# A change to a kernel

A Trainium2 kernel in Tile. Each change is traced through the code before it is run; then its result is given, and at the end why.

## The inputs

From the reference program:

~~~python
kernel_name = 'mk_gnn_preln_d1_gnn_r8_57709c'
_drawn_inputs = setup_inputs
def setup_inputs(seed: int=0):
    np.random.seed(seed)
    _w = jnp.asarray
    def _rec_inputs():
        import jax
        import jax.numpy as jnp
        _gk = jax.random.key(seed)
        x = -0.0003713 + 1 * jax.random.normal(jax.random.fold_in(_gk, 1), (12500, 128), jnp.float32)
        src = jax.random.randint(jax.random.fold_in(_gk, 2), (200000,), 0, 12500, jnp.int32)
        dst = jax.random.randint(jax.random.fold_in(_gk, 3), (200000,), 0, 12500, jnp.int32)
        _o = jnp.argsort(dst, stable=True)
        src = src[_o]
        dst = dst[_o]
        return (x, src, dst)
    x, src, dst = _rec_inputs()
    def _L0_gnn_setup():
        import jax, jax.numpy as jnp
        import numpy as np
        N, E, D, H = (12500, 75000, 128, 512)
        key = jax.random.key(seed)
        ks = jax.random.split(key, 9)
        s = 0.05
        return {'z': jax.random.normal(ks[0], (N, D), dtype=jnp.float32), 'edge_index': jax.random.randint(ks[1], (2, E), 0, N, dtype=jnp.int64), 'Wg': jax.random.normal(ks[2], (D, D), dtype=jnp.float32) * s, 'Ws': jax.random.normal(ks[3], (D, D), dtype=jnp.float32) * s, 'bg': jnp.zeros((D,), dtype=jnp.float32), 'W1': jax.random.normal(ks[4], (D, H), dtype=jnp.float32) * s, 'b1': jnp.zeros((H,), dtype=jnp.float32), 'W2': jax.random.normal(ks[5], (H, H), dtype=jnp.float32) * s, 'b2': jnp.zeros((H,), dtype=jnp.float32), 'W3': jax.random.normal(ks[6], (H, D), dtype=jnp.float32) * s, 'b3': jnp.zeros((D,), dtype=jnp.float32)}
    _L0_gnn_all = _L0_gnn_setup()
    _L0_gnn_in = {k: v for k, v in _L0_gnn_all.items() if k in ('Wg', 'Ws', 'bg', 'W1', 'b1', 'W2', 'b2', 'W3', 'b3')}
    del _L0_gnn_all
    return {'x': x, 'src': src, 'dst': dst, 'L0_gnn_Wg': _L0_gnn_in['Wg'], 'L0_gnn_Ws': _L0_gnn_in['Ws'], 'L0_gnn_bg': _L0_gnn_in['bg'], 'L0_gnn_W1': _L0_gnn_in['W1'], 'L0_gnn_b1': _L0_gnn_in['b1'], 'L0_gnn_W2': _L0_gnn_in['W2'], 'L0_gnn_b2': _L0_gnn_in['b2'], 'L0_gnn_W3': _L0_gnn_in['W3'], 'L0_gnn_b3': _L0_gnn_in['b3']}
def setup_inputs(seed=0):
    import zlib
    import numpy as np
    out = dict(_drawn_inputs(seed))
    spreads = {'L0_gnn_bg': (0.0, 0.1),
     'L0_gnn_b1': (0.0, 0.1),
     'L0_gnn_b2': (0.0, 0.1),
     'L0_gnn_b3': (0.0, 0.1)}
    factors = {}
    for name, (base, spread) in spreads.items():
        noise = np.random.default_rng([zlib.crc32(name.encode()), seed]).standard_normal(out[name].shape)
        drawn = base * np.exp(spread * noise) if base else spread * noise
        out[name] = jnp.asarray(drawn.astype(out[name].dtype))
    for name, factor in factors.items():
        out[name] = (out[name] * factor).astype(out[name].dtype)
    return out
~~~

## The kernel

This version passes the check below. Parts that the changes do not touch are left out, as marked.

~~~python
from contextlib import ExitStack
import concourse.bass as bass
import concourse.tile as tile
from concourse import mybir
from concourse._compat import with_exitstack
F32 = mybir.dt.float32
BF16 = mybir.dt.bfloat16
I32 = mybir.dt.int32
U8 = mybir.dt.uint8
AF = mybir.ActivationFunctionType
ALU = mybir.AluOpType
AX = mybir.AxisListType
PSUM = bass.MemoryType.PSUM
P = 128
EPS = 1e-5
CPR = 16
BLK = 512
PIECE = 10
GRP = 8
NRAW = 10
RAW0 = 256
STEP = 112
AHEAD = 24
LATE = 28
LEAD = 16
QUICK = 1312
SPREAD = 8
EVERY = 4
AT = 3
SHARES = 22, 90, 94
FROM, UNTIL = 104, 1540
SBUFS = 4
MARGIN = 18
TOGETHER = 4
LOADS = 32, 16, 16
TAB_AT = 17728
WINDOWS = ((0, 144), (1496, 88), (1536, 56), (1552, 40))
W_RAW = 160
W = 24
W_MAX = max(W_RAW, *(w for _, w in WINDOWS))
TILE_EVERY = 14
PAST = 255
MAY_BE_OFF = 240
SEEN = 656
TOLD = 14
EARLY = 3
NCOPY = 4
GPIECE = 16
GAHEAD = 3
def windowed(ctx, tc, x, src, dst, Wg, Ws, bg, W1, b1, W2, b2, W3, b3, out, flag):
    nc = tc.nc
    N, D = x.shape
    (E,) = src.shape
    H = W1.shape[1]
    HM = H // P
    NT = -(-N // P)
    NP = NT * P
    ROW = CPR * P
    NROW = -(-E // ROW)
    FULL = E // ROW
    REST = E - FULL * ROW
    NCH = -(-E // P)
    LAST = E - (NCH - 1) * P
    NCOL = NROW * CPR
# ... lines 65 to 68 left out
    def raw(c):
        return RAW0 <= c < RAW1 and (c - RAW0) % STEP < GRP
    def first(w, span=per):
        return (span - w) // 2
    def window(c):
        if raw(c):
            return per * (c - c % GRP) + first(W_RAW, per * GRP), W_RAW
        w = [w for c0, w in WINDOWS if c0 <= c][-1]
        return per * c + first(w), w
    each = E // N
    spans = [(first(W_RAW, per * GRP) - per * GRP, W_RAW + per * GRP), *((first(w) - per, w + per) for _, w in WINDOWS)]
    off = max(max(-f, f + w) for f, w in spans)
    ahead_of = P + MAY_BE_OFF
    past_end = P * (each + 1) + SEEN
    pad_dst = 2 * N // (PAST + 1) * (PAST + 1) + PAST
    assert each * N == E and pad_dst >= 2 * N - PAST and 0 < NT * P - N < P
    under, over = off + -(-ahead_of // each), off + -(-(SEEN - MAY_BE_OFF) // each)
    assert off + max(under, over) <= PAST
    assert all(under <= n <= N - over or n % (PAST + 1) != PAST for n in range(N))
    lanes = ([], [], [])
    slots = [c for c in range(AT, NCH, EVERY) if FROM <= c < UNTIL and not raw(c)]
    owed = [0.5 * n for n in SHARES] + [0.5 * (len(slots) - sum(SHARES))]
    for c in slots:
        owed = [o + n for o, n in zip(owed, [*SHARES, len(slots) - sum(SHARES)])]
        kind = max(range(4), key=lambda k: owed[k])
        owed[kind] -= len(slots)
        if kind < 3:
            lanes[kind].append(c)
    apart = sum(lanes, [])
    blocks, n = [], 0
    for w in [BLK] * (N // BLK - 1) + [BLK // 2] + [P] * 2 + [P - 16]:
        blocks.append((n, w))
        n += w
    blocks.append((n, N - n))
    assert 0 < N - n <= P
    dram = ctx.enter_context(tc.tile_pool(name="dram", bufs=1, space=bass.MemoryType.DRAM))
    const = ctx.enter_context(tc.tile_pool(name="const", bufs=1))
    raws = ctx.enter_context(tc.tile_pool(name="raws", bufs=1))
    rows_in = ctx.enter_context(tc.tile_pool(name="rows_in", bufs=AHEAD))
    rows_one = ctx.enter_context(tc.tile_pool(name="rows_one", bufs=SBUFS))
    ps_c = ctx.enter_context(tc.tile_pool(name="ps_c", bufs=1, space=PSUM))
    ps_a = ctx.enter_context(tc.tile_pool(name="ps_a", bufs=2, space=PSUM))
    ps_m = ctx.enter_context(tc.tile_pool(name="ps_m", bufs=3, space=PSUM))
    ps_b = ctx.enter_context(tc.tile_pool(name="ps_b", bufs=1, space=PSUM))
    ps_t = ctx.enter_context(tc.tile_pool(name="ps_t", bufs=1, space=PSUM))
    rsrc = const.tile([P, NRAW, GRP], I32, name="rsrc")
    rdst = const.tile([P, NRAW, GRP], I32, name="rdst")
# ... lines 116 to 119 left out
    setup = tc.tile_pool(name="setup", bufs=1)
    sp = setup.__enter__()
    jp = sp.tile([P, P], I32, name="jp")
    nc.gpsimd.iota(jp, pattern=[[1, P]], base=0, channel_multiplier=-1)
    lane_i = sp.tile([P, W_MAX], I32, name="lane_i")
    nc.gpsimd.iota(lane_i, pattern=[[1, W_MAX]], base=0, channel_multiplier=0)
    chunk_i = sp.tile([NROW, CPR], I32, name="chunk_i")
    nc.gpsimd.iota(chunk_i, pattern=[[1, CPR]], base=0, channel_multiplier=CPR)
    raw_i = sp.tile([P, NRAW], I32, name="raw_i")
    nc.gpsimd.iota(raw_i, pattern=[[per * STEP, NRAW]], base=window(RAW0)[0], channel_multiplier=0)
    raw_rows = []
    for g in range(NRAW):
        t = raws.tile([P, GRP, D], F32, name=f"raw{g}")
        for j in range(GRP):
# ... lines 134 to 136 left out
            )
        raw_rows.append(t)
    ident = const.tile([P, P], F32, name="ident")
    nc.vector.tensor_scalar(ident, jp, 0.0, None, op0=ALU.is_equal)
    eps = const.tile([P, 1], F32, name="eps")
    nc.vector.memset(eps, EPS)
    shared = ps_c.tile([P, BLK], F32, name="shared")
    lane = shared[:, :W_MAX]
    stats_raw = shared[:, BLK - 2 * NRAW * GRP :].rearrange("p (s c) -> p s c", s=2)
    assert W_MAX + 2 * NRAW * GRP <= BLK
    nc.vector.tensor_copy(lane, lane_i)
    def flat(t):
        return t.rearrange("p a b -> p (a b)")
    htab = dram.tile([NP, D], F32, name="htab")
    bytes_at = dram.tile([ahead_of + NROW * ROW + past_end], U8, name="bytes_at")
    tab = const.tile([P, NP], F32, name="tab")
    scol = const.tile([P, NCOL], I32, name="scol")
    ROWB = 4 * D
    places = [const.tile([NROW, CPR // EVERY, P], I32, name=f"place{i}") for i in range(2)]
    dloc = const.tile([P, NCOL], F32, name="dloc")
    OHS = 5
    oh_bufs = [const.tile([P, GRP, W], F32, name=f"oh{i}") for i in range(OHS)]
    near = const.tile([P, NRAW, GRP], F32, name="near")
    degs = const.tile([P, NT], F32, name="degs")
    found = const.tile([P, NT], F32, name="found")
    firsts = const.tile([NROW, CPR], F32, name="firsts")
    bases = const.tile([NROW, CPR], I32, name="bases")
    zeros = const.tile([P, P], BF16, name="zeros")
    nc.vector.memset(zeros, 0.0)
    begins = const.tile([1, NT], I32, name="begins")
    parity = const.tile([P, 2], F32, name="parity")
    for i in range(2):
        nc.vector.tensor_scalar(parity[:, i : i + 1], jp[:, :1], -1.0, float(i * P), op0=ALU.mult, op1=ALU.add)
    def spread(f, k):
        return f[:, :, None].to_broadcast([P, k, D])
    def centre(pool, xt, k, stats, bufs=2):
        nc.vector.tensor_reduce(stats[:, 0], xt, AX.X, ALU.add)
        nc.vector.scalar_tensor_tensor(xt, spread(stats[:, 0], k), -1.0 / D, xt, op0=ALU.mult, op1=ALU.add)
        sq = (pool.tile([P, PIECE, D], F32, name="sq") if bufs > 1 else pool.tile([P, GRP, W_RAW], F32, name="ohr", bufs=1)[:, :, :D])[:, :k]
        if bufs > 1:
            nc.scalar.activation(sq, xt, AF.Square)
        else:
            nc.vector.tensor_tensor(sq, xt, xt, op=ALU.mult)
        nc.vector.tensor_reduce(stats[:, 1], sq, AX.X, ALU.add)
    def factors(stats):
        nc.scalar.activation(stats[:, 1], stats[:, 1], AF.Sqrt, bias=eps, scale=1.0 / D)
        nc.vector.reciprocal(stats[:, 1], stats[:, 1])
    def scale(h, xt, k, stats):
        nc.vector.scalar_tensor_tensor(h, xt, 0.0, spread(stats[:, 1], k), op0=ALU.max, op1=ALU.mult)
    with tc.tile_pool(name="ln", bufs=2) as ln:
        def indices(name, a, pad, keep):
            r = sp.tile([NROW, ROW], I32, name="idx_raw")
# ... lines 189 to 201 left out
            else:
                r8 = sp.tile([NROW, ROW], U8, name="r8")
                nc.scalar.copy(r8, r.bitcast(U8).rearrange("r (e b) -> r e b", b=4)[:, :, 0])
                end = ahead_of + NROW * ROW
                nc.scalar.dma_start(bytes_at[ahead_of:end].rearrange("(r e) -> r e", e=ROW), r8)
                past = sp.tile([1, max(ahead_of, past_end)], U8, name="past")
# ... lines 208 to 210 left out
            rf = sp.tile([NROW, ROW], F32, name="idx_f")
            nc.vector.tensor_copy(rf, r)
            if name == "dst":
                by_chunk = rf.rearrange("r (q p) -> r q p", p=P)
                nc.vector.tensor_copy(firsts, by_chunk[:, :, 0])
                base = sp.tile([NROW, CPR], F32, name="base")
                nc.vector.tensor_tensor(base, firsts, lo, op=ALU.max)
                nc.vector.tensor_tensor(base, base, hi, op=ALU.min)
                nc.vector.tensor_copy(bases, base)
                nc.vector.tensor_tensor(
                    by_chunk, by_chunk, base[:, :, None].to_broadcast([NROW, CPR, P]), op=ALU.subtract
                )
            for q0 in range(0, CPR, 4):
                p = ps_m.tile([P, 4, P], F32, name="pm")
                for q in range(4):
                    nc.tensor.transpose(p[:, q, :NROW], rf[:, (q0 + q) * P : (q0 + q + 1) * P], ident[:NROW, :NROW])
                keep(q0, p[:, :, :NROW].rearrange("p q r -> p r q"))
        def by_row(t):
            return t.rearrange("p (r q) -> p r q", q=CPR)
        def keep_src(q0, p):
            nc.vector.tensor_copy(by_row(scol)[:, :, q0 : q0 + 4], p)
        def keep_dst(q0, p):
            nc.vector.tensor_copy(by_row(dloc)[:, :, q0 : q0 + 4], p)
        pieces = [(0, 4), (4, PIECE - 4)] + [(t, min(PIECE, NT - t)) for t in range(PIECE, NT, PIECE)]
        for i, (t0, k) in enumerate(pieces):
            xt = ln.tile([P, PIECE, D], F32, name="xt", bufs=3)
            whole = min(N - t0 * P, k * P) // P
            rest = min(N - t0 * P, k * P) - whole * P
            if rest:
                nc.vector.memset(xt[:, whole, :], 0.0)
            nc.sync.dma_start(xt[:, :whole, :], x[t0 * P : (t0 + whole) * P, :].rearrange("(t p) d -> p t d", p=P))
            if rest:
                nc.sync.dma_start(xt[:rest, whole, :], x[(t0 + whole) * P : N, :])
            if i == 1:
                indices("src", src, 0, keep_src)
            stats = ps_a.tile([P, BLK], F32, name="agg")[:, : 2 * k].rearrange("p (s t) -> p s t", s=2)
            xt = xt[:, :k]
            centre(ln, xt, k, stats)
            factors(stats)
            h = ln.tile([P, PIECE, D], F32, name="h", bufs=2)
            scale(h[:, :k], xt, k, stats)
            nc.sync.dma_start(htab[t0 * P : (t0 + k) * P, :].rearrange("(t p) d -> p t d", p=P), h[:, :k])
        number = sp.tile([NROW, CPR], F32, name="number")
        nc.vector.tensor_copy(number, chunk_i)
        lo, hi, more = (sp.tile([NROW, CPR], F32, name=n) for n in ("lo", "hi", "more"))
        w0 = WINDOWS[0][1]
        for t, off in ((lo, first(w0)), (hi, first(w0) + w0 - W)):
            nc.vector.tensor_scalar(t, number, float(per), float(off), op0=ALU.mult, op1=ALU.add)
        for (_, w0), (c0, w) in zip(WINDOWS, WINDOWS[1:]):
            for t, off in ((lo, first(w) - first(w0)), (hi, first(w) + w - first(w0) - w0)):
                nc.vector.tensor_scalar(more, number, float(c0), float(off), op0=ALU.is_ge, op1=ALU.mult)
                nc.vector.tensor_tensor(t, t, more, op=ALU.add)
        nc.vector.tensor_scalar(lo, lo, 0.0, None, op0=ALU.max)
        nc.vector.tensor_scalar(hi, hi, float(N - W), None, op0=ALU.min)
        indices("dst", dst, pad_dst, keep_dst)
        steps = dloc[:, RAW0:RAW1].rearrange("p (u k) -> p u k", k=STEP)
# ... lines 267 to 271 left out
    wg = const.tile([P, D], F32, name="wg")
    nc.scalar.dma_start(wg, Wg)
    ws = const.tile([P, D], F32, name="ws")
    nc.scalar.dma_start(ws, Ws)
    w1 = const.tile([P, H], F32, name="w1")
    nc.scalar.dma_start(w1, W1)
    w2 = const.tile([P, HM, H], F32, name="w2")
    nc.scalar.dma_start(w2, W2.rearrange("(k p) f -> p k f", p=P))
    w3 = const.tile([P, HM, D], F32, name="w3")
    nc.scalar.dma_start(w3, W3.rearrange("(k p) f -> p k f", p=P))
    bgc = const.tile([P, 1], F32, name="bgc")
    nc.scalar.dma_start(bgc, bg.rearrange("(p o) -> p o", o=1))
    b1c = const.tile([P, HM], F32, name="b1c")
    b2c = const.tile([P, HM], F32, name="b2c")
# ... lines 286 to 288 left out
    b3c = const.tile([P, 1], F32, name="b3c")
    nc.scalar.dma_start(b3c, b3.rearrange("(p o) -> p o", o=1))
    hbytes = htab.rearrange("n d -> (n d)").bitcast(U8)
    first_only = const.tile([P, 2], F32, name="first_only")
    nc.vector.memset(first_only[:, :1], 1.0)
    nc.vector.memset(first_only[:, 1:], 0.0)
    minus = const.tile([P, P], F32, name="minus")
    nc.vector.tensor_scalar(minus, ident, -1.0, None, op0=ALU.mult)
    ident_ones = const.tile([P, 1], F32, name="ident_ones")
    nc.vector.memset(ident_ones, 1.0)
    ed = ctx.enter_context(tc.tile_pool(name="ed", bufs=3))
    ml = ctx.enter_context(tc.tile_pool(name="ml", bufs=2))
    rows_t, ohs, acc = {}, {}, {}
    class pe:
        def matmul(*a, **k):
            tc.keep_in_program_order(nc.tensor.matmul(*a, **k))
        def transpose(*a, **k):
            tc.keep_in_program_order(nc.tensor.transpose(*a, **k))
    def sp_dma(*a):
        tc.keep_in_program_order(nc.sync.dma_start(*a))
    def gather(c):
        r = rows_in.tile([P, D], F32, name="rows")
        nc.gpsimd.indirect_dma_start(
            out=r, out_offset=None, in_=htab,
            in_offset=bass.IndirectOffsetOnAxis(ap=scol[:, c : c + 1], axis=0),
        )
        rows_t[c] = r
    def offsets(lane, c, p0):
        step, first_at = (4, TAB_AT) if lane else (ROWB, 0)
        r, q = divmod(c, CPR)
        kind = (mybir.EngineType.SP, mybir.EngineType.Activation, mybir.EngineType.DVE)[lane]
        loads, vs = nc.values_load_multi_w_load_instructions(
            places[min(lane, 1)][r : r + 1, q // EVERY, p0 : p0 + LOADS[lane]], engines=[kind], min_val=first_at,
            max_val=first_at + (N - 1) * step,
            skip_runtime_bounds_check_because="src holds rows of x, as the indirect DMAs take it to",
        )
        for ld in loads:
            if lane == 2 and last:
                tc.add_manual_dep(
# ... lines 328 to 330 left out
            tc.keep_in_program_order(ld)
        if lane:
            vs = [v.with_bounds(min_val=first_at, max_val=first_at + (N - 1) * step, guaranteed_mod_val=0, out_of_modulus=4) for v in vs]
        return enumerate(vs, p0)
    def row_loads(lane):
        for c in lanes[lane]:
            r = rows_one.tile([P, D], F32, name="srows")
            rows_t[c] = r
            rb = r.bitcast(U8)
            for p0 in range(0, P, LOADS[0]):
                for p, v in offsets(lane, c, p0):
                    sp_dma(rb[p : p + 1, :], hbytes[bass.ds(v, ROWB)].rearrange("(o b) -> o b", o=1))
                    if (p + 1) % TOGETHER == 0:
                        yield
    columns, last = {}, []
    def two(lane, c, p0):
        by_pair = columns[c].rearrange("p (t i) -> p i t", t=2)
        at_v = dict(offsets(lane, c, p0))
        for p in range(p0, p0 + LOADS[lane], 2):
            a, b = (tab[:, bass.ds((at_v[q] - TAB_AT) // 4, 1)] for q in (p, p + 1))
            yield p, by_pair[:, p // 2], a, b
    def column_copies():
        for c in lanes[1]:
            columns[c] = ed.tile([P, P], F32, name="cols1", bufs=3)
            for p0 in range(0, P, LOADS[1]):
                for p, to, *ab in two(1, c, p0):
                    for t, of in enumerate(ab):
                        tc.keep_in_program_order(nc.scalar.copy(to[:, t : t + 1], of))
                    if (p + 2) % TOGETHER == 0:
                        yield
    def column_pairs():
        for c in lanes[2]:
            columns[c] = ed.tile([P, P], F32, name="cols2", bufs=4)
            for p0 in range(0, P, LOADS[2]):
                for p, to, a, b in two(2, c, p0):
                    last[:] = [tc.keep_in_program_order(nc.vector.scalar_tensor_tensor(
                        to, first_only, a, b.to_broadcast([P, 2]), op0=ALU.mult, op1=ALU.add
                    ))]
                yield
    def turn(c):
        pt, both = ps_m.tile([P, 4, P], F32, name="pm"), columns.pop(c)
        if c in lanes[1]:
            pe.transpose(pt[:, 0, :], both, ident)
        else:
            pe.matmul(pt[:, 0, :], both, ident, start=True, stop=False, skip_group_check=True)
            pe.matmul(pt[: P // 2, 0, :], both[:, P // 2 :], minus, start=False, stop=True, skip_group_check=True)
        r = ed.tile([P, D], F32, name="turned", bufs=4)
        act.copy(r, pt[:, 0, :])
        rows_t[c] = r
    class act:
        def activation(*a, **k):
            tc.keep_in_program_order(nc.scalar.activation(*a, **k))
        def copy(*a):
            tc.keep_in_program_order(nc.scalar.copy(*a))
    def raw_stats(i):
        return stats_raw[:, :, i * GRP : (i + 1) * GRP]
    def raw_scaled(i):
        h = raw_rows[i]
        scale(h, h, GRP, raw_stats(i))
        for j in range(GRP):
            rows_t[RAW0 + i * STEP + j] = h[:, j]
    nearby, newest = {}, []
    def onehot(g):
        k = min(GRP, NCH - g * GRP)
        is_raw = raw(g * GRP)
        w = W_RAW if is_raw else W
        oh = ed.tile([P, GRP, W_RAW], F32, name="ohr", bufs=1) if is_raw else oh_bufs[g % OHS]
        newest[:] = [nc.vector.tensor_tensor(
            oh[:, :k, :w], lane[:, None, :w].to_broadcast([P, k, w]),
            dloc[:, g * GRP : g * GRP + k][:, :, None].to_broadcast([P, k, w]), op=ALU.is_equal,
        )]
        ohs[g] = oh
    def told_begins():
        less = flat(ed.tile([P, GRP, W_RAW], F32, name="ohr", bufs=1)).bitcast(U8)
        less = less[:NROW, : NT * CPR].rearrange("r (t q) -> r t q", q=CPR)
        nc.vector.scalar_tensor_tensor(
            less, firsts[:, None, :].to_broadcast([NROW, NT, CPR]), 1.0 / P,
            lane[:NROW, :NT, None].to_broadcast([NROW, NT, CPR]), op0=ALU.mult, op1=ALU.is_lt,
        )
        many = degs[:NROW, :]
        nc.vector.tensor_reduce(many, less, AX.X, ALU.add)
        p = flat(ps_m.tile([P, 4, P], F32, name="pm"))
        pe.matmul(p[:1, :NT], ident_ones[:NROW], many, start=True, stop=True)
        nc.vector.tensor_scalar(begins, p[:1, :NT], float(P), float(ahead_of - P - MAY_BE_OFF), op0=ALU.mult, op1=ALU.add)
    told = {}
    def seen(t):
        if t % TOLD == 0:
            u = min(t + TOLD, NT)
            loads, vs = nc.values_load_multi_w_load_instructions(
                begins[:1, t:u], engines=[mybir.EngineType.SP], min_val=0, max_val=NCH * P,
                skip_runtime_bounds_check_because="a count of chunks is at most the number of chunks",
            )
            for ld in loads:
                tc.keep_in_program_order(ld)
            told.update(enumerate(vs, t))
        w = ed.tile([P, SEEN], U8, name="nearby", bufs=4)
        at_v = bytes_at[bass.ds(told.pop(t), (P - 1) * each + SEEN)]
        sp_dma(w, bass.AP(tensor=at_v.tensor, offset=at_v.offset, ap=[[each, P], [1, SEEN]]))
        nearby[t] = w
    def tallied(t):
# ... lines 431 to 434 left out
        if newest:
            tc.add_manual_dep(
# ... lines 437 to 443 left out
    def checked():
# ... lines 445 to 448 left out
        ext = const.tile([P, 2, k], F32, name="ext")
# ... lines 450 to 457 left out
        worst = const.tile([P, 2], F32, name="worst")
# ... lines 459 to 461 left out
    def outside(worst):
        k = N - (NT - 1) * P
        nc.vector.tensor_reduce(worst[:, 1:], found[:, : NT - 1], AX.X, ALU.add)
        nc.vector.tensor_tensor(worst[:k, 1:], worst[:k, 1:], found[:k, NT - 1 :], op=ALU.add)
        p = flat(ps_m.tile([P, 4, P], F32, name="pm"))
        pe.matmul(p[:1, :2], ident_ones, worst, start=True, stop=True)
        missed = const.tile([1, 1], F32, name="missed")
        nc.vector.tensor_scalar(missed, p[:1, 1:2], float(E), None, op0=ALU.not_equal)
        nc.vector.tensor_tensor(flag, p[:1, :1], missed, op=ALU.max)
# ... lines 471 to 477 left out
    def count(b):
        n, m = blocks[b]
        t0, t1 = n // P, -(-(n + m) // P)
        dg = flat(ps_m.tile([P, 4, P], F32, name="pm"))
        for t in range(t0, t1):
            pe.transpose(dg[:, (t - t0) * P : (t - t0 + 1) * P], degs[:, t : t + 1].to_broadcast([P, P]), ident)
        rd = ml.tile([P, BLK], F32, name="rd", bufs=2)
        nc.vector.tensor_copy(rd[:, :m], dg[:, n - t0 * P : n - t0 * P + m])
        rds[b] = rd
    across = [[c for c in reach[b] if c in reach[b + 1]] for b in range(len(blocks) - 1)] + [[]]
    inside = [[c for c in cs if c not in across[b] and (b == 0 or c not in across[b - 1])] for b, cs in enumerate(reach)]
    assert all(sum(c in cs for cs in across + inside) == 1 for c in range(NCH))
    edge = {}
    def edge_span(b):
        spans = [window(c) for c in across[b]]
        return min(lo for lo, _ in spans), max(lo + w for lo, w in spans)
    places_of = {}
    def place(c, a0, a1):
        if raw(c):
            lo, w = window(c)
            return slice(max(lo, a0), min(lo + w, a1)), slice(max(lo, a0) - lo, min(lo + w, a1) - lo)
        if c not in places_of:
            r, q = divmod(c, CPR)
# ... lines 501 to 505 left out
            for ld in loads:
                tc.keep_in_program_order(ld)
            places_of.update(enumerate(vs, c))
        lo, w = window(c)
        most = min(lo + w, a1) - W
        at_v = places_of.pop(c).with_bounds(min_val=min(max(lo, a0), most), max_val=most)
        return bass.ds(at_v, W), slice(0, W)
    def moved(s, by):
        if isinstance(s, slice):
            return slice(s.start - by, s.stop - by)
        return bass.ds(s.start - by, W)
    def cleared(pool, name, w):
        t = pool.tile([P, BLK], F32, name=name)
        pe.matmul(
            t[:, :w], zeros, zeros[:, :1].to_broadcast([P, w]), start=True, stop=False, skip_group_check=True
        )
        return t
    def add(c):
        rows, oh = rows_t.pop(c), ohs[c // GRP][:, c % GRP]
        b = min(b for b, cs in enumerate(reach) if c in cs)
        n, m = blocks[b]
        if c in across[b]:
# ... lines 528 to 530 left out
            to, of = place(c, e0, e1)
            pe.matmul(
                edge[b][:, moved(to, e0)], rows, oh[:, of], start=False, stop=(c == across[b][-1]), skip_group_check=True
            )
            if c == across[b][-1]:
                sums = ed.tile([P, 288], F32, name="sums", bufs=4)
                act.copy(sums[:, : e1 - e0], edge.pop(b)[:, : e1 - e0])
                edges[b] = sums
            return
        if b not in acc:
            acc[b] = cleared(ps_a, "agg", m)
        to, of = place(c, n, n + m)
        pe.matmul(
            acc[b][:, moved(to, n)], rows, oh[:, of], start=False, stop=(c == inside[b][-1]), skip_group_check=True
        )
    edges = {}
    def merged(b, mT):
        n, m = blocks[b]
        rd = rds.pop(b)
        parts = []
        if inside[b]:
            spans = [window(c) for c in inside[b]]
            parts.append((max(min(lo for lo, _ in spans), n), min(max(lo + w for lo, w in spans), n + m), acc[b], n))
        for e in (b - 1, b):
            if e >= 0 and across[e]:
                e0, e1 = edge_span(e)
                parts.append((max(e0, n), min(e1, n + m), edges[e], e0))
        cuts = sorted({a for a0, a1, _, _ in parts for a in (a0, a1)})
        for a0, a1 in zip(cuts, cuts[1:]):
            over = [t[:, a0 - o : a1 - o] for p0, p1, t, o in parts if p0 <= a0 and a1 <= p1]
            out = mT[:, a0 - n : a1 - n]
            s = over[0]
            for t in over[1:]:
                nc.vector.tensor_tensor(out, s, t, op=ALU.add)
                s = out
            nc.vector.tensor_tensor(out, s, rd[:, a0 - n : a1 - n], op=ALU.mult)
    owns, xss, stores = {}, {}, []
    def own(s):
        n0 = s * BLK
        k = -(-min(BLK, N - n0) // P)
        hb = ml.tile([P, BLK // P, D], F32, name="xb")
        sp_dma(hb[:, :k], htab[n0 : n0 + k * P, :].rearrange("(t p) d -> p t d", p=P))
        owns[s] = hb
    def own_turned(s):
        k = -(-min(BLK, N - s * BLK) // P)
        hb = owns.pop(s)
        pt = ps_t.tile([P, BLK // P, P], F32, name="pt")
        for t in range(k):
            pe.transpose(pt[:, t, :], hb[:, t, :], ident)
        act.copy(tab[:, s * BLK : s * BLK + k * P], pt[:, :k, :].rearrange("p t n -> p (t n)"))
    def own_part(b):
        n0, n = blocks[b]
        whole = n // P
        if n == BLK:
            xb = ml.tile([P, BLK // P, D], F32, name="xb")
        else:
            xb = ml.tile([P, -(-n // P), D], F32, name=f"xs{b}", bufs=1)
        if whole:
            sp_dma(xb[:, :whole, :], x[n0 : n0 + whole * P, :].rearrange("(t p) d -> p t d", p=P))
        if n > whole * P:
            sp_dma(xb[: n - whole * P, whole, :], x[n0 + whole * P : n0 + n, :])
        xss[b] = xb
    mTs, h0s, h1s, h2s, h3s = {}, {}, {}, {}, {}
    def costs(b):
        n = blocks[b][1]
        return n, 4 * (n / 2400 + 0.003), 0.5 + n / 1200
    def wide(b):
        return (P, 2) if blocks[b][1] <= P else (BLK, 1)
    def mean(b):
        n, mm, hop = costs(b)
        yield 0, 0
        size, bufs = wide(b)
        mTs[b] = ml.tile([P, size], F32, name=f"mT_{size}", bufs=bufs)
        merged(b, mTs[b])
    def part0(b):
        n, mm, hop = costs(b)
        n0 = blocks[b][0]
        yield mm, 0
        p0 = flat(ps_m.tile([P, 4, P], F32, name="pm"))
        pe.matmul(p0[:, :n], ws, tab[:, n0 : n0 + n], start=True, stop=False)
        yield mm, n / 90
        pe.matmul(p0[:, :n], wg, mTs.pop(b)[:, :n], start=False, stop=True)
        size, bufs = wide(b)
        h0s[b] = ml.tile([P, size], F32, name=f"h0_{size}", bufs=bufs)
        act.activation(h0s[b][:, :n], p0[:, :n], AF.Relu, bias=bgc)
    def part1(b, spread):
        n, mm, hop = costs(b)
        size, bufs = wide(b)
        h0, h1s[b] = h0s.pop(b), ml.tile([P, HM, size], F32, name=f"h1_{size}", bufs=bufs)
        for m in range(HM):
            if spread and m > 1:
                yield 0, 0
            yield mm, hop if m == 0 else 0
            p1 = flat(ps_m.tile([P, 4, P], F32, name="pm"))
            pe.matmul(p1[:, :n], w1[:, m * P : (m + 1) * P], h0[:, :n], start=True, stop=True)
            act.activation(h1s[b][:, m, :n], p1[:, :n], AF.Tanh, bias=b1c[:, m : m + 1])
    def part2(b):
        n, mm, hop = costs(b)
        size, bufs = wide(b)
        if n == BLK:
            own_part(b)
        h1, h2s[b] = h1s.pop(b), ml.tile([P, HM, size], F32, name=f"h2_{size}", bufs=bufs)
        for m in range(HM):
            p2 = flat(ps_m.tile([P, 4, P], F32, name="pm"))
            for kk in range(HM):
                yield mm, hop if m == 0 and kk == HM - 1 else 0
                pe.matmul(
                    p2[:, :n], w2[:, kk, m * P : (m + 1) * P], h1[:, kk, :n], start=(kk == 0), stop=(kk == HM - 1)
                )
            act.activation(h2s[b][:, m, :n], p2[:, :n], AF.Tanh, bias=b2c[:, m : m + 1])
    def part3(b):
        n, mm, hop = costs(b)
        h2 = h2s.pop(b)
        p3 = flat(ps_m.tile([P, 4, P], F32, name="pm"))
        for kk in range(HM):
            yield mm, hop if kk == HM - 1 else 0
            pe.matmul(p3[:, :n], w3[:, kk, :], h2[:, kk, :n], start=(kk == 0), stop=(kk == HM - 1))
        size, bufs = wide(b)
        h3s[b] = ml.tile([P, size], F32, name=f"h3_{size}", bufs=bufs)
        act.activation(h3s[b][:, :n], p3[:, :n], AF.Identity, bias=b3c)
    def part4(b):
        n0, (n, mm, hop) = blocks[b][0], costs(b)
        k, whole = -(-n // P), n // P
        rest = n - whole * P
        xb, h3 = xss.pop(b), h3s.pop(b)
        yield k * 0.225, hop
        po = ps_t.tile([P, BLK // P, P], F32, name="pt")
        for t in range(k):
            r = min(P, n - t * P)
            pe.transpose(po[:r, t, :], h3[:, t * P : t * P + r], ident)
        o = ml.tile([P, BLK // P, D], F32, name="o")
        if whole:
            nc.vector.tensor_tensor(o[:, :whole], po[:, :whole], xb[:, :whole], op=ALU.add)
            stores.append((at, out[n0 : n0 + whole * P, :].rearrange("(t p) d -> p t d", p=P), o[:, :whole, :]))
        if rest:
            nc.vector.tensor_tensor(o[:rest, whole], po[:rest, whole], xb[:rest, whole], op=ALU.add)
            stores.append((at, out[n0 + whole * P : n0 + n, :], o[:rest, whole, :]))
    def one_by_one(*parts):
        for part in parts:
            yield from part()
    def layers(b, prev, older):
        part = lambda f, *a: lambda: f(*a)
        of = lambda block, *parts: [] if block is None else [part(f, block) for f in parts]
        if reach[b][-1] + LEAD < QUICK:
            return one_by_one(
                part(mean, b), *of(older, part3), part(part0, b), *of(prev, part2), *of(older, part4),
                part(part1, b, True),
            )
        return one_by_one(
            *of(older, part3), *of(prev, part2), *of(older, part4), *of(prev, part3, part4),
            part(mean, b), part(part0, b), part(part1, b, False), *of(b, part2, part3, part4),
        )
    order = [c for c in range(NCH) if not raw(c) and c not in apart]
    def load_times(lane):
        use = [sum(o < c for o in order) for c in lanes[lane]]
        if not use:
            return
        step = (use[-1] - use[0]) // max(1, len(use) - 1)
        use = [max(FROM - 46 + MARGIN, use[0] - step), *use] if lane else [use[0] - step * k for k in range(SBUFS - 1, 0, -1)] + use
        if lane == 0:
            use = [max(u, FROM // 2 + 7 * step // 8 * i) for i, u in enumerate(use)]
        some = LOADS[2] if lane == 2 else TOGETHER
        for i in range(len(lanes[lane])):
            for k in range(P // some):
                yield max(1, use[i] + (use[i + 1] - use[i]) * k * some // P - (0, MARGIN, MARGIN + GRP)[lane])
    loading = [
        (loads, list(load_times(i))) for i, loads in enumerate((row_loads(0), column_copies(), column_pairs()))
    ]
    turns = sorted((max(1, sum(o < c for o in order) - MARGIN // 2), c) for c in sum(lanes[1:], []))
    work, done, nxt, behind = [], 0, 0, 0
    ngrp = -(-NCH // GRP)
    now = at = 0
    def store(upto):
        while stores and stores[0][0] <= upto:
            sp_dma(*stores.pop(0)[1:])
    def soonest():
        two = work[: 2 if len(work) > 1 and work[1][3] < work[0][3] and work[0][4] else 1]
        return min(two, key=lambda w: max(w[2], now), default=None)
    def go_on(w):
        nonlocal now
        if w:
            now = max(now, w[2]) + w[1]
            w[1:4] = *next(w[0], (None, 0)), w[3] + 1
            w[2] += now
            if w[1] is None:
                work.remove(w)
    nown = -(-N // BLK)
    own(0)
    own(1)
    own_turned(0)
    own(2)
    onehot(0)
    onehot(1)
    told_begins()
    for t in range(EARLY):
        seen(t)
    counted = 0
    for c in range(NCH):
        g = c // GRP
        at = c
        store(c if c >= QUICK else c - LATE)
        if c % GRP == 0 and g + 2 < ngrp:
            onehot(g + 2)
# ... lines 734 to 741 left out
        if c % (GRP // 2) == 0 and g + 2 < ngrp:
            copies, times = loading[2]
            while times and times[0] <= behind:
                times.pop(0)
                next(copies, 0)
        while c % GRP == GRP // 2 and counted < len(blocks) and reach[counted][-1] // GRP <= g + (c >= QUICK):
            count(counted)
            counted += 1
        while nxt < len(order) and nxt < behind + AHEAD:
            gather(order[nxt])
            nxt += 1
        if not raw(c) and c not in apart:
            behind += 1
            for rows_of_lane, times in loading[:2]:
                while times and times[0] <= behind:
                    times.pop(0)
                    next(rows_of_lane, 0)
            while turns and turns[0][0] <= behind:
                turn(turns.pop(0)[1])
        if c >= QUICK:
            there = 7.5 + 1.251 * (NRAW * GRP + order.index(c)) if c not in apart else 0
            if c == QUICK:
                now = there - SPREAD
            while soonest() and max(now, soonest()[2]) < there:
                go_on(soonest())
            now = max(now, there) + 0.27
        add(c)
        lead = LEAD if c < QUICK else 2
        if done < len(blocks) and (c - lead if across[done] else c) >= reach[done][-1]:
            quick = reach[done][-1] + LEAD >= QUICK
            prev, older = (i if i >= 0 and reach[i][-1] + LEAD < QUICK else None for i in (done - 1, done - 2))
            older = None if quick and prev is None else older
            work.append([layers(done, prev, older), 0, 0, 0, quick and blocks[done][1] <= P])
            done += 1
        if c % TILE_EVERY == 1 and c // TILE_EVERY < NT:
            tallied(c // TILE_EVERY)
            if c // TILE_EVERY == NT - 1:
                outside(worst)
            if c // TILE_EVERY + EARLY < NT:
                seen(c // TILE_EVERY + EARLY)
        if c % 2 == 1 and c // 2 + 1 < nown:
            own_turned(c // 2 + 1)
            if c // 2 + 3 < nown:
                own(c // 2 + 3)
        if c < QUICK:
            if c % 2 == 0:
                go_on(work[0] if work else None)
        if c == QUICK:
            for b, (_, n) in enumerate(blocks):
                if n < BLK:
                    own_part(b)
    while soonest():
        go_on(soonest())
        store(NCH)
def general(ctx, tc, x, src, dst, Wg, Ws, bg, W1, b1, W2, b2, W3, b3, out):
    nc = tc.nc
    N, D = x.shape
    (E,) = src.shape
    H = W1.shape[1]
    HM = H // P
    assert D == P and H % P == 0
    NT = -(-N // P)
    NP = NT * P
    TAIL = N - (NT - 1) * P
    NR = NP + P
    ROW = CPR * P
    NROW = -(-E // ROW)
    FULL = E // ROW
    REST = E - FULL * ROW
    NGROUP = -(-E // (NCOPY * P))
    assert NROW <= P and NT <= P and TAIL < P and REST
    dram = ctx.enter_context(tc.tile_pool(name="g_dram", bufs=1, space=bass.MemoryType.DRAM))
    const = ctx.enter_context(tc.tile_pool(name="g_const", bufs=1))
    keep = ctx.enter_context(tc.tile_pool(name="g_keep", bufs=1))
    htab = dram.tile([NP, D], F32, name="htab")
    agg = [dram.tile([NR, D], F32, name=f"agg{j}") for j in range(NCOPY)]
    jp = const.tile([P, P], I32, name="jp")
    nc.gpsimd.iota(jp, pattern=[[1, P]], base=0, channel_multiplier=-1)
    ident = const.tile([P, P], F32, name="ident")
    nc.vector.tensor_scalar(ident, jp, 0.0, None, op0=ALU.is_equal)
    before = const.tile([P, P], F32, name="before")
    nc.vector.tensor_scalar(before, jp, 0.0, None, op0=ALU.is_lt)
    lane_i = const.tile([P, P], I32, name="lane_i")
    nc.gpsimd.iota(lane_i, pattern=[[1, P]], base=0, channel_multiplier=0)
    lane = const.tile([P, P], BF16, name="lane")
    nc.vector.tensor_copy(lane, lane_i)
    spare_i = const.tile([P, 1], I32, name="spare_i")
    nc.gpsimd.iota(spare_i, pattern=[[1, 1]], base=NP, channel_multiplier=1)
    spare = const.tile([P, 1], F32, name="spare")
    nc.vector.tensor_copy(spare, spare_i)
    eps = const.tile([P, 1], F32, name="eps")
    nc.vector.memset(eps, EPS)
    pieces = [(t, min(GPIECE, NT - t)) for t in range(0, NT, GPIECE)]
    xs = []
    for i, (t0, nt) in enumerate(pieces):
        xt = keep.tile([P, nt, D], F32, name=f"x{i}")
        rows = min(N - t0 * P, nt * P)
        whole = rows // P
        if rows < nt * P:
            nc.vector.memset(xt[:, whole, :], 0.0)
        nc.sync.dma_start(xt[:, :whole, :], x[t0 * P : (t0 + whole) * P, :].rearrange("(t p) d -> p t d", p=P))
        if rows < nt * P:
            nc.sync.dma_start(xt[:TAIL, whole, :], x[(t0 + whole) * P : N, :])
        xs.append(xt)
    cols_pool = tc.tile_pool(name="g_cols", bufs=1)
    cols = cols_pool.__enter__()
    setup = tc.tile_pool(name="g_setup", bufs=1)
    sp = setup.__enter__()
    raw = {}
    for name, a, pad in (("src", src, 0), ("dst", dst, N)):
        r = sp.tile([NROW, ROW], I32, name=f"{name}_raw")
# ... lines 853 to 859 left out
    wg = const.tile([P, D], F32, name="wg")
    nc.scalar.dma_start(wg, Wg)
    ws = const.tile([P, D], F32, name="ws")
    nc.scalar.dma_start(ws, Ws)
    w1 = const.tile([P, H], F32, name="w1")
    nc.scalar.dma_start(w1, W1)
    w2 = const.tile([P, HM, H], F32, name="w2")
    nc.scalar.dma_start(w2, W2.rearrange("(k p) f -> p k f", p=P))
    w3 = const.tile([P, HM, D], F32, name="w3")
    nc.scalar.dma_start(w3, W3.rearrange("(k p) f -> p k f", p=P))
    bgc = const.tile([P, 1], F32, name="bgc")
    nc.scalar.dma_start(bgc, bg.rearrange("(p o) -> p o", o=1))
    b1c = const.tile([P, HM], F32, name="b1c")
    b2c = const.tile([P, HM], F32, name="b2c")
# ... lines 874 to 876 left out
    b3r = const.tile([P, D], F32, name="b3r")
    nc.scalar.dma_start(b3r, bass.AP(tensor=b3.tensor, offset=b3.offset, ap=[[0, P], [1, D]]))
    ZC = NR * D // P // 9
    zero = sp.tile([P, ZC], F32, name="zero")
# ... lines 881 to 886 left out
    NCOL = NROW * CPR
    dcol = cols.tile([P, NROW, CPR], F32, name="dcol")
    scol = cols.tile([P, NROW, CPR], I32, name="scol")
    ps_tr = tc.tile_pool(name="g_ps_tr", bufs=2, space=PSUM)
    pst = ps_tr.__enter__()
    for name, col in (("src", scol), ("dst", dcol)):
        rf = sp.tile([NROW, ROW], F32, name=f"{name}_f", tag="rf")
        nc.vector.tensor_copy(rf, raw[name])
        for q0 in range(0, CPR, 4):
            p = pst.tile([P, 4, P], F32, name="tr")
# ... lines 897 to 901 left out
    to_spare = cols.tile([P, NCOL], F32, name="to_spare")
    nc.vector.tensor_scalar(to_spare, dcol, -1.0, spare, op0=ALU.mult, op1=ALU.add)
    dint = sp.tile([P, NCOL], I32, name="dint")
    nc.vector.tensor_copy(dint, dcol)
    part = sp.tile([P, NCOL], I32, name="part")
    nc.vector.tensor_scalar(part, dint, P - 1, None, op0=ALU.bitwise_and)
    dlow = cols.tile([P, NCOL], BF16, name="dlow")
    nc.vector.tensor_copy(dlow, part)
    part2 = sp.tile([P, NCOL], I32, name="part2", tag="part")
    nc.vector.tensor_scalar(part2, dint, 7, None, op0=ALU.logical_shift_right)
    dhigh = cols.tile([P, NCOL], BF16, name="dhigh")
    nc.vector.tensor_copy(dhigh, part2)
    hT = []
    with tc.tile_pool(name="g_ln", bufs=2) as ln:
        for i, (t0, nt) in enumerate(pieces):
            st = ln.tile([P, GPIECE, 6], F32, name="st")
            mv = ln.tile([P, GPIECE, 2], F32, name="mv")
# ... lines 919 to 921 left out
            rstd = ln.tile([P, GPIECE], F32, name="rstd")
            shift = ln.tile([P, GPIECE], F32, name="shift")
# ... lines 924 to 928 left out
            h = ln.tile([P, GPIECE, D], F32, name="h")
# ... lines 930 to 934 left out
            ht = keep.tile([P, nt * P], F32, name=f"hT{i}")
            for a in range(0, nt, 4):
                k = min(4, nt - a)
                p = pst.tile([P, 4, P], F32, name="tr")
# ... lines 939 to 947 left out
    rdeg = keep.tile([P, NT], F32, name="rdeg")
    G = NCOPY
    with (
        tc.tile_pool(name="g_ed", bufs=2) as ed,
        tc.tile_pool(name="g_ed_in", bufs=GAHEAD + 1) as ed_in,
        tc.tile_pool(name="g_ps_b", bufs=2, space=PSUM) as ps_b,
        tc.tile_pool(name="g_ps_s", bufs=2, space=PSUM) as ps_s,
        tc.tile_pool(name="g_ps_d", bufs=1, space=PSUM) as ps_d,
    ):
        deg = ps_d.tile([P, NT], F32, name="deg")
        def gather(g):
            rows = ed_in.tile([P, G, D], F32, name="rows")
            for j in range(G):
                c = g * G + j
                nc.gpsimd.indirect_dma_start(
                    out=rows[:, j, :], out_offset=None, in_=htab,
                    in_offset=bass.IndirectOffsetOnAxis(ap=scol[:, c : c + 1], axis=0),
                )
            return rows
        def add(g, rows):
            cs = slice(g * G, (g + 1) * G)
            across = ps_b.tile([P, G, P], F32, name="across")
# ... lines 970 to 972 left out
            same = ed.tile([P, G, P], F32, name="same")
# ... lines 974 to 976 left out
            dup = ed.tile([P, G, P], F32, name="dup")
            nc.vector.tensor_tensor(dup, same, before[:, None, :].to_broadcast([P, G, P]), op=ALU.mult)
            cnt = ed.tile([P, G], F32, name="cnt")
            nc.vector.tensor_reduce(cnt, dup, AX.X, ALU.add)
            off = ed.tile([P, G], F32, name="off")
            nc.vector.scalar_tensor_tensor(off, cnt, 0.0, to_spare[:, cs], op0=ALU.is_gt, op1=ALU.mult)
            idx = ed.tile([P, G], I32, name="idx", bufs=4)
            nc.vector.tensor_tensor(idx, off, dcol[:, cs], op=ALU.add)
            sums = ps_s.tile([P, G, D], F32, name="sums")
            for j in range(G):
                nc.tensor.matmul(sums[:, j, :], same[:, j, :], rows[:, j, :], start=True, stop=True)
            sums_sb = ed.tile([P, G, D], F32, name="sums_sb", bufs=4)
# ... lines 989 to 994 left out
            low = ed.tile([P, G, P], BF16, name="low")
# ... lines 996 to 999 left out
            high = ed.tile([P, G, NT], BF16, name="high")
# ... lines 1001 to 1017 left out
    with (
        tc.tile_pool(name="g_ml_in", bufs=3) as ml_in,
        tc.tile_pool(name="g_ml", bufs=2) as ml,
        tc.tile_pool(name="g_ps_t", bufs=2, space=PSUM) as ps_t,
        tc.tile_pool(name="g_ps_m", bufs=4, space=PSUM) as ps_m,
        tc.tile_pool(name="g_ps_o", bufs=2, space=PSUM) as ps_o,
    ):
        for t0 in range(0, NT, 4):
# ... lines 1026 to 1028 left out
            parts = ml_in.tile([P, NCOPY, 4, D], F32, name="parts")
# ... lines 1030 to 1034 left out
            mean = ml.tile([P, 4, D], F32, name="mean")
            nc.vector.tensor_tensor(mean[:, :k], parts[:, 0, :k], parts[:, 1, :k], op=ALU.add)
            other = ml.tile([P, 4, D], F32, name="other")
# ... lines 1038 to 1042 left out
            pt = ps_t.tile([P, 4, P], F32, name="pt")
            for t in range(k):
                nc.tensor.transpose(pt[:, t, :], mean[:, t, :], ident)
            mT = ml.tile([P, 4 * P], F32, name="mT")
            nc.vector.tensor_copy(mT[:, :n], pt[:, :k, :].rearrange("p t n -> p (t n)"))
            p0 = ps_m.tile([P, 4 * P], F32, name="pm")
            nc.tensor.matmul(p0[:, :n], ws, hT[i][:, a * P : a * P + n], start=True, stop=False)
            nc.tensor.matmul(p0[:, :n], wg, mT[:, :n], start=False, stop=True)
            h0 = ml.tile([P, 4 * P], F32, name="h0")
            nc.scalar.activation(h0[:, :n], p0[:, :n], AF.Relu, bias=bgc)
            h1 = ml.tile([P, HM, 4 * P], F32, name="h1")
            for m in range(HM):
                p1 = ps_m.tile([P, 4 * P], F32, name="pm")
                nc.tensor.matmul(p1[:, :n], w1[:, m * P : (m + 1) * P], h0[:, :n], start=True, stop=True)
                nc.scalar.activation(h1[:, m, :n], p1[:, :n], AF.Tanh, bias=b1c[:, m : m + 1])
            h2 = ml.tile([P, HM, 4 * P], F32, name="h2")
            for m in range(HM):
                p2 = ps_m.tile([P, 4 * P], F32, name="pm")
# ... lines 1061 to 1066 left out
            po = ps_o.tile([P, 4, D], F32, name="po")
# ... lines 1068 to 1073 left out
            o = ml.tile([P, 4, D], F32, name="o")
# ... lines 1075 to 1082 left out
def gnn_kernel(ctx: ExitStack, tc: tile.TileContext, *args):
    nc = tc.nc
    keep = ctx.enter_context(tc.tile_pool(name="flags", bufs=1))
    flag = keep.tile([1, 1], I32, name="flag")
    with ExitStack() as inner:
        windowed(inner, tc, *args, flag)
    outside = nc.values_load(flag, min_val=0, max_val=P)
    with tc.If(outside > 0):
        with ExitStack() as inner:
            general(inner, tc, *args)
_INS = [
# ... lines 1094 to 1096 left out
_OUTS = [((12500, 128), "float32")]
def kernel(**inputs):
# ... lines 1099 to 1105 left out
    for name in _INS:
        a = _np.ascontiguousarray(inputs[name])
        arrays[f"in_{name}_dram"] = a
        args.append(nc.dram_tensor(f"in_{name}_dram", a.shape, _mybir.dt.from_np(a.dtype), kind="ExternalInput").ap())
    for i, (shape, dtype) in enumerate(_OUTS):
        dt = _mybir.dt.from_np(_np.dtype(dtype))
        args.append(nc.dram_tensor(f"out_{i}_dram", shape, dt, kind="ExternalOutput").ap())
# ... lines 1113 to 1118 left out
~~~

## The check

Each version is built for the chip and then run in the instruction-level simulator with its race detector on. The run must end, and the outputs must be finite and agree with the reference within bounds. A version can fail by a data race, a semaphore race, a deadlock, NaN or inf, wrong values, a read of memory that it has not written, or a refusal by the build. The simulator fills memory that was never written with NaN and refuses most reads of bytes that still belong to an earlier tile. Tile gives a tile its slot at its first write; tiles of one tag take their slots in the order in which the code first writes them, while other ready work may be reordered; a deadlock over slots is found when the kernel is built.

## Change 1, to the kernel above

~~~diff
--- before.py
+++ after.py
@@ -27,8 +27,8 @@
 SPREAD = 8
 EVERY = 4
 AT = 3
-SHARES = 22, 90, 94
-FROM, UNTIL = 104, 1540
+SHARES = 24, 104, 102
+FROM, UNTIL, ROWS_FROM = 24, 1540, 104
 SBUFS = 4
 MARGIN = 18
 TOGETHER = 4
@@ -87,11 +87,13 @@
     assert all(under <= n <= N - over or n % (PAST + 1) != PAST for n in range(N))
     lanes = ([], [], [])
     slots = [c for c in range(AT, NCH, EVERY) if FROM <= c < UNTIL and not raw(c)]
-    owed = [0.5 * n for n in SHARES] + [0.5 * (len(slots) - sum(SHARES))]
+    late = sum(c >= ROWS_FROM for c in slots)
+    owed = [0.5] * 4
     for c in slots:
-        owed = [o + n for o, n in zip(owed, [*SHARES, len(slots) - sum(SHARES)])]
+        shares = [SHARES[0] / late * (c >= ROWS_FROM), *(n / len(slots) for n in SHARES[1:])]
+        owed = [o + n for o, n in zip(owed, [*shares, 1 - sum(shares)])]
         kind = max(range(4), key=lambda k: owed[k])
-        owed[kind] -= len(slots)
+        owed[kind] -= 1
         if kind < 3:
             lanes[kind].append(c)
     apart = sum(lanes, [])
@@ -232,6 +234,16 @@
         def keep_dst(q0, p):
             nc.vector.tensor_copy(by_row(dloc)[:, :, q0 : q0 + 4], p)
         pieces = [(0, 4), (4, PIECE - 4)] + [(t, min(PIECE, NT - t)) for t in range(PIECE, NT, PIECE)]
+        def turned(h, t0, k):
+            for s in range(0, k, 4):
+                m = min(4, k - s)
+                pt = ps_t.tile([P, BLK // P, P], F32, name="pt")
+                for t in range(m):
+                    nc.tensor.transpose(pt[:, t, :], h[:, s + t, :], ident)
+                nc.scalar.copy(
+                    tab[:, (t0 + s) * P : (t0 + s + m) * P], pt[:, :m, :].rearrange("p t n -> p (t n)")
+                )
+        unturned = []
         for i, (t0, k) in enumerate(pieces):
             xt = ln.tile([P, PIECE, D], F32, name="xt", bufs=3)
             whole = min(N - t0 * P, k * P) // P
@@ -247,9 +259,13 @@
             xt = xt[:, :k]
             centre(ln, xt, k, stats)
             factors(stats)
+            while unturned:
+                turned(*unturned.pop())
             h = ln.tile([P, PIECE, D], F32, name="h", bufs=2)
             scale(h[:, :k], xt, k, stats)
             nc.sync.dma_start(htab[t0 * P : (t0 + k) * P, :].rearrange("(t p) d -> p t d", p=P), h[:, :k])
+            unturned.append((h, t0, k))
+        turned(*unturned.pop())
         number = sp.tile([NROW, CPR], F32, name="number")
         nc.vector.tensor_copy(number, chunk_i)
         lo, hi, more = (sp.tile([NROW, CPR], F32, name=n) for n in ("lo", "hi", "more"))
@@ -564,20 +580,7 @@
                 nc.vector.tensor_tensor(out, s, t, op=ALU.add)
                 s = out
             nc.vector.tensor_tensor(out, s, rd[:, a0 - n : a1 - n], op=ALU.mult)
-    owns, xss, stores = {}, {}, []
-    def own(s):
-        n0 = s * BLK
-        k = -(-min(BLK, N - n0) // P)
-        hb = ml.tile([P, BLK // P, D], F32, name="xb")
-        sp_dma(hb[:, :k], htab[n0 : n0 + k * P, :].rearrange("(t p) d -> p t d", p=P))
-        owns[s] = hb
-    def own_turned(s):
-        k = -(-min(BLK, N - s * BLK) // P)
-        hb = owns.pop(s)
-        pt = ps_t.tile([P, BLK // P, P], F32, name="pt")
-        for t in range(k):
-            pe.transpose(pt[:, t, :], hb[:, t, :], ident)
-        act.copy(tab[:, s * BLK : s * BLK + k * P], pt[:, :k, :].rearrange("p t n -> p (t n)"))
+    xss, stores = {}, []
     def own_part(b):
         n0, n = blocks[b]
         whole = n // P
@@ -686,9 +689,9 @@
         if not use:
             return
         step = (use[-1] - use[0]) // max(1, len(use) - 1)
-        use = [max(FROM - 46 + MARGIN, use[0] - step), *use] if lane else [use[0] - step * k for k in range(SBUFS - 1, 0, -1)] + use
+        use = [use[0] - step, *use] if lane else [use[0] - step * k for k in range(SBUFS - 1, 0, -1)] + use
         if lane == 0:
-            use = [max(u, FROM // 2 + 7 * step // 8 * i) for i, u in enumerate(use)]
+            use = [max(u, ROWS_FROM // 2 + 7 * step // 8 * i) for i, u in enumerate(use)]
         some = LOADS[2] if lane == 2 else TOGETHER
         for i in range(len(lanes[lane])):
             for k in range(P // some):
@@ -714,11 +717,6 @@
             w[2] += now
             if w[1] is None:
                 work.remove(w)
-    nown = -(-N // BLK)
-    own(0)
-    own(1)
-    own_turned(0)
-    own(2)
     onehot(0)
     onehot(1)
     told_begins()
@@ -779,10 +777,6 @@
                 outside(worst)
             if c // TILE_EVERY + EARLY < NT:
                 seen(c // TILE_EVERY + EARLY)
-        if c % 2 == 1 and c // 2 + 1 < nown:
-            own_turned(c // 2 + 1)
-            if c // 2 + 3 < nown:
-                own(c // 2 + 3)
         if c < QUICK:
             if c % 2 == 0:
                 go_on(work[0] if work else None)
~~~

### Trace

1. The diff, in order.
   - Constants: `SHARES` 24, 104, 102; `FROM` 24; new `ROWS_FROM` 104.
   - Lane choice: unit-scaled `owed`, with lane 0 fed only from `ROWS_FROM`.
   - `turned` and `unturned`: new PE transposes of `h` into `ps_t` tag `pt` (one bank), and a ScalarE copy into `tab`.
   - LN loop: `turned` runs one piece late, and once more after the loop.
   - `own`, `own_turned`, `owns` and `nown` go, with their `xb` loads from `htab`.
   - `load_times`: the floor of lanes 1 and 2 is dropped; lane 0's floor uses `ROWS_FROM`.
   - The calls before and inside the chunk loop go.

2. Does `tab` receive every column that it had? NT = 98, NP = 12544. Pieces are (0,4), (4,6), (10,10), ..., (90,8).
   - Piece (0,4): s = 0, m = 4, columns 0:512.
   - Piece (4,6): s = 0 and 4, m = 4 and 2, columns 512:1024 and 1024:1280.
   - Piece (10,10): m = 4, 4, 2, columns 1280:2560.
   - Piece (90,8): m = 4, 4, columns 11520:12544.

   There is no gap or overlap. The old source was `htab`, stored from the same `h[:, :k]`, so the values match. In the last piece, whole = 7 and rest = 84. `nc.vector.memset(xt[:, whole, :], 0.0)` fills the padding, and LN of zeros gives 0 times a finite 1/sqrt(EPS), so no NaN reaches the transposes.

3. Are the operands legal and written? Each transpose takes an SBUF [128,128] fp32 tile and `ident`, and writes 512 bytes per partition into the 2 KiB `pt` tile; four fill one bank. ScalarE may read PSUM and write SBUF. `ps_t`, `tab` and `ident` all exist before the LN loop. The copy reads only `pt[:, :m, :]`, exactly what was transposed. `pt` has one slot: the next group waits for the copy of the previous one, and neither needs anything later in the code.

4. Can `h` slots jam or be overwritten? `h` has bufs=2. On trip i, `turned` reads h(i-1) before h(i) is first written; h(i+1) reuses the slot of h(i-1), whose readers (DMA and transposes) are already in the code. The last `turned` stands inside the `with` that holds `ln`. No cycle forms, and the release waits for the reads.

5. Which waits went with the removed block? The `xb` DMA read of `htab`, and PE and ScalarE program-order pins around `tab`. The new transposes and copies are unpinned. Could a column copy `tab[:, bass.ds(...)]` run before the fill? The fill precedes it in the code and writes the same tile, so Tile's RAW tracking puts each reader behind it, for ScalarE and VectorE alike; `part0` reads `tab` too. Previously the fill ended near c = 47 and loads needed a late start; now it is complete in the code before any lane begins. `xb` is still allocated by `own_part`, with fewer users.

6. Lane selection by hand. Slots run 27, 31, ..., 1539: 379, less 20 raw, is 359; `late` = 339. Rates: lane 0 is 0.0708 when late, lane 1 0.2897, lane 2 0.2841, the rest 0.4262 early and 0.3554 late. The picks are 27 gather, 31 lane 1, 35 lane 2, 39 gather, 43 lane 1, 47 lane 2, 51 and 55 gather, 59 lane 1, 63 lane 2. Could lane 0 be picked before 104? It stays at 0.5, while the other three sum to 2.5 after each addition, so one is at least 0.83. No. At 107 gather, 111 lane 1, 115 gather, 119 lane 2, and at 123 lane 0 holds 0.854 against 0.801, so it is picked.

7. Are `columns` complete when `turn` pops them? Lane 1: `use` of 31 is 31, the next (43) is 41; step is about 11. The list begins [20, 31, 41]. Loads of 31 fall at behind 2 to 12, and `turn` at 31 - 9 = 22. Loads of 43 run 13 to 22, with its turn at 32. In general loads end by use - 18, and 32 times match 32 yields of 4 columns. Lane 2: uses 34, 44, 58, 68; the prefix is 23. The times of 35 are clamped to at least 1 and end at 6, with its turn at 25. They are polled every fourth chunk, a lag far below the 17 of slack. Eight times match eight yields of 16. At the end, 1539 is in group 192, and `g + 2 < ngrp` (196) holds until 1552. Both closed.

8. Do the tile rings hold? `cols2` has 4 slots: 35 is live 1 to 25, 47 from 8 to 35, 63 from 18 to 49, 75 from 32 to 59; the fifth starts near 42, after 35's turn. Generally three gaps must exceed 17, and each is about 10. `cols1` has 3 slots: two gaps must exceed 9. `turned` tiles have 4 slots: turns at 22, 25, 32, 35, so the fifth comes well after the first `add`. No pinned instruction waits on a later one here.

9. Lane 0 now starts earlier in the order than its floor might allow. U0 for 123: seven lane 1 and seven lane 2 chunks precede it, so 109. Step is about 47, and `7 * step // 8` is 41. The floors are 52, 93, 134, 175, 216. Chunk 0 loads over 52 to 93, before 109. The next lane 0 pick needs about 14 more slots, near 179, with use about 156; its loads end by 134. The third, near 203, ends by 175; the fourth, near 250, by 216. After that the unfloored entries give roughly three steps of lead. With `SBUFS` = 4, chunk 4 starts no earlier than U1, after chunk 0's `add`. This was the most fragile arithmetic, and it holds with 16 positions to spare at the first use.

10. Do early chunks have their offsets? c % 4 == 3 gives `q // EVERY` in 0..3 for every slot, inside the [NROW, 4, P] tiles. The fill of `places` is in the omitted part of `indices`; that call precedes the loop and is not edited, and it cannot be inspected. `offsets`, `add`, `checked`, `place`, `tallied`, `kernel` and one stretch of the main loop are partly left out too.

11. PSUM pressure from earlier turns: each takes a `pm` slot and frees it by `act.copy`. Before QUICK only `work[0]` advances, holding at most one open accumulator across a yield, so two of three slots remain. Engine accesses to a bank stay within tracked tiles, so no collision arises.

12. Forecast by weight. SBUF and PSUM allocations do not grow; the removed names have no printed use left. The riskiest new access is the early dynamic read of `tab` at behind 1 or 2, closed by `turned(*unturned.pop())` standing before the lanes in the code, with a tracked write on the same tile. Lane 0's first load window, 93 against 109, is the next risk and also closes. What remains is unseen lines. A pass is expected.

Verdict before the run: it passes the check (chance of passing: 88 in 100).

### Result

The version passed the check.

## Why change 1 passed

A near version read memory that it had not written, or went out of bounds:

~~~text
RuntimeError: Attempt to read data for sbuf tensor srows_1817 (id: 142) accessed memory that's partially uninitialized
~~~

From that version to this one:

~~~diff
--- before.py
+++ after.py
@@ -29,5 +29,5 @@
 AT = 3
 SHARES = 24, 104, 102
-FROM, UNTIL = 24, 1540
+FROM, UNTIL, ROWS_FROM = 24, 1540, 104
 SBUFS = 4
 MARGIN = 18
@@ -88,9 +88,11 @@
     lanes = ([], [], [])
     slots = [c for c in range(AT, NCH, EVERY) if FROM <= c < UNTIL and not raw(c)]
-    owed = [0.5 * n for n in SHARES] + [0.5 * (len(slots) - sum(SHARES))]
+    late = sum(c >= ROWS_FROM for c in slots)
+    owed = [0.5] * 4
     for c in slots:
-        owed = [o + n for o, n in zip(owed, [*SHARES, len(slots) - sum(SHARES)])]
+        shares = [SHARES[0] / late * (c >= ROWS_FROM), *(n / len(slots) for n in SHARES[1:])]
+        owed = [o + n for o, n in zip(owed, [*shares, 1 - sum(shares)])]
         kind = max(range(4), key=lambda k: owed[k])
-        owed[kind] -= len(slots)
+        owed[kind] -= 1
         if kind < 3:
             lanes[kind].append(c)
@@ -690,5 +692,5 @@
         use = [use[0] - step, *use] if lane else [use[0] - step * k for k in range(SBUFS - 1, 0, -1)] + use
         if lane == 0:
-            use = [max(u, FROM // 2 + 7 * step // 8 * i) for i, u in enumerate(use)]
+            use = [max(u, ROWS_FROM // 2 + 7 * step // 8 * i) for i, u in enumerate(use)]
         some = LOADS[2] if lane == 2 else TOGETHER
         for i in range(len(lanes[lane])):
~~~

The version holds because each lane 0 tile gets all 128 row loads before its `add`. Chunk i loads between `use[i]` and `use[i + 1]` of the padded list. With `(c >= ROWS_FROM)` in the shares, lane 0's first pick is chunk 123: 14 chunks of the other lanes precede it, so its use is at 109. `ROWS_FROM // 2 + 7 * step // 8 * i`, with step about 47, gives the window 52 to 93, 16 positions early.

In the near version `FROM` is 24 for lane 0 too. Recounting `owed` gives the picks gather, 1, 2, gather, 1, 2, gather, then lane 0 at chunk 55. Chunks 31, 35, 43 and 47 are apart, so its use is 51. Step is about 50, and the floors are 12 and 12 + 43 = 55. The last two groups of four rows fall due at 52 and 53, after `add` has read the tile at `behind` = 51. The message names an `srows` tile that is "partially uninitialized", which fits; it prints no chunk, so chunk 55 is the likely one. The rule comes from the code (`yield` times against `behind`), and the refusal to read unwritten bytes from the checker.

Its `tab` fill sits outside the differing lines, so that risk is closed by tracked program order.

On a chip. No chip run of this version is shown, and a pass in the simulator leaves that open.

The trace in hindsight. The forecast was right. Step 9 decided it, with step 6: first lane 0 chunk 123, use 109, window 52 to 93. Recounts agree: 359 slots, 339 late, 7 picks in each other lane before 123, windows of lanes 1 and 2 ending ahead of their turns. One sentence of step 9 is false: the entries after 216 are not unfloored. The floors grow by 41 per chunk against a step of about 47 and stay above the unfloored entries until about the fourteenth, so the fifth chunk loads over 216 to 257 for a use near 297, a lead of about 40 positions and not three steps. The lead still grows by about 6 per chunk from 16, so the conclusion stands. Steps 10 and 12 left the unseen parts of `indices`, `add` and the main loop open, and the pass settles those for the simulator only. Step 9 took its later uses (156, 203, 250) from average spacing, not from counted picks.

To carry over. When a change moves the first chunk of a lane whose loads are issued piecemeal by a position counter, recompute the last load time of that first chunk, floors included, against the position at which it is consumed.
